# A change to a kernel

A Trainium2 kernel in raw Bass. Each change is traced through the code before it is run; then its result is given, and at the end why.

## The inputs

From the reference program:

~~~python
kernel_name = 'mk_adj_resnorm_d2_adj_r2_af69b3'
_drawn_inputs = setup_inputs
def setup_inputs(seed: int=0):
    np.random.seed(seed)
    _w = jnp.asarray
    def _rec_inputs():
        import jax
        import jax.numpy as jnp
        _gk = jax.random.key(seed)
        x = -0.000929 + 1 * jax.random.normal(jax.random.fold_in(_gk, 1), (8, 2048, 64), jnp.float32)
        _a = jax.random.bernoulli(jax.random.fold_in(_gk, 2), 0.000976562, (8, 2048, 2048))
        _a = jnp.logical_or(_a, jnp.eye(2048, dtype=bool))
        _af = _a.astype(jnp.float32)
        _af = _af * jax.random.uniform(jax.random.fold_in(_gk, 3), (8, 2048, 2048), jnp.float32, 0.05, 1)
        adj = _af
        return (x, adj)
    x, adj = _rec_inputs()
    def _L0_gnn_setup():
        import jax, jax.numpy as jnp
        import numpy as np
        B, N, C, R = (4, 2048, 64, 16)
        EPS = 1e-12
        key = jax.random.key(seed)
        k_x, k_w, k_u = jax.random.split(key, 3)
        x = jax.random.normal(k_x, (B, N, C), dtype=jnp.float32)
        W = jax.random.uniform(k_w, (B, N, N), dtype=jnp.float32)
        U = 0.01 * jax.random.normal(k_u, (N, R), dtype=jnp.float32)
        w_scale = jnp.asarray(1.0, dtype=jnp.float32)
        return {'x': x, 'W': W, 'U': U, 'w_scale': w_scale}
    _L0_gnn_all = _L0_gnn_setup()
    _L0_gnn_in = {k: v for k, v in _L0_gnn_all.items() if k in ('U', 'w_scale')}
    del _L0_gnn_all
    def _L1_gnn_setup():
        import jax, jax.numpy as jnp
        import numpy as np
        key = jax.random.key(seed)
        k1, k2 = jax.random.split(key)
        B, N, D = (16, 1024, 64)
        nodes = jax.random.normal(k1, (B, N, D), dtype=jnp.float32)
        edges = jax.random.uniform(k2, (B, N, N), dtype=jnp.float32)
        return {'nodes': nodes, 'edges': edges}
    _L1_gnn_all = _L1_gnn_setup()
    _L1_gnn_in = {k: v for k, v in _L1_gnn_all.items() if k in ()}
    del _L1_gnn_all
    return {'x': x, 'adj': adj, 'L0_gnn_U': _L0_gnn_in['U'], 'L0_gnn_w_scale': _L0_gnn_in['w_scale']}
def setup_inputs(seed=0):
    import zlib
    import numpy as np
    out = dict(_drawn_inputs(seed))
    spreads = {}
    factors = {'L0_gnn_U': 64.0}
    for name, (base, spread) in spreads.items():
        noise = np.random.default_rng([zlib.crc32(name.encode()), seed]).standard_normal(out[name].shape)
        drawn = base * np.exp(spread * noise) if base else spread * noise
        out[name] = jnp.asarray(drawn.astype(out[name].dtype))
    for name, factor in factors.items():
        out[name] = (out[name] * factor).astype(out[name].dtype)
    return out
~~~

## The kernel

This version passes the check below. Lines that stand in the diff are not repeated here, as marked.

~~~python
from contextlib import ExitStack
import concourse.bass as bass
from concourse import mybir
ALU = mybir.AluOpType
ACT = mybir.ActivationFunctionType
F32 = mybir.dt.float32
BF16 = mybir.dt.bfloat16
AX = mybir.AxisListType
P = 128
B, N, C = 8, 2048, 64
R = 16
NB = N // P
G = 4
NG = NB // G
SW = G * P
EPS_DEG = 1e-12
EPS_LN = 1e-5
TERMS = 8
H, M, L = 0, 1, 2
STAT_PARTS = (H, M, H, M, L, H, L, M)
MOVE_PARTS = (H, H, M, M, H, L, M, L)
# ... lines 22 to 31 stand in the diff
    for _r in range(G):
# ... lines 33 to 38 stand in the diff
            return ctx.enter_context(nc.sbuf_tensor(name, shape, dt))
        def sem(name):
            return ctx.enter_context(nc.semaphore(name))
        w_sb = sb("w_sb", [P, NB, N])
# ... lines 43 to 50 stand in the diff
        pick = sb("pick", [P, 1])
        row_parts = sb("row_parts", [P, NB, NG])
        deg = sb("deg", [P, NB])
        d_sb = sb("d_sb", [P, NB])
        scaled_d = sb("scaled_d", [P, NB])
        w_low = sb("w_low", [P, NB])
        w_up = sb("w_up", [P, NB])
        denom = sb("denom", [P, NB])
        scale_sb = sb("scale_sb", [P, 1])
        minus_half = sb("minus_half", [P, NB])
        mean = sb("mean", [P, 2, G])
        var = sb("var", [P, 2, G])
        rstd = sb("rstd", [P, 2, G])
        acc = [ctx.enter_context(nc.psum_tensor(f"acc{c}", [P, SW], F32)) for c in range(NG)]
        ps_w = [ctx.enter_context(nc.psum_tensor(f"ps_w{i}", [P, SW], F32)) for i in range(2)]
        ps_a = [ctx.enter_context(nc.psum_tensor(f"ps_a{i}", [P, SW], F32)) for i in range(2)]
        x_res = k_sb[:, 0:NB * C].rearrange("p (n c) -> p n c", c=C)
        y_sb = k_sb[:, NB * C:NB * C + SW]
        t_sb = [k_sb[:, NB * C + SW + i * G * C:NB * C + SW + (i + 1) * G * C].rearrange("p (n c) -> p n c", c=C)
                for i in range(2)]
        def in_w(row, cols, dt=F32):
            ap = w_sb[:, row, 0:cols]
            return ap if dt == F32 else ap.bitcast(dt)
        u_nat = in_w(12, NB * R).rearrange("p (n r) -> p n r", r=R)
        u_rest = w_sb[:, 12, 512:512 + NB * R].rearrange("p (n r) -> p n r", r=R)
        u_part = [w_sb[:, 12, 1024 + 128 * i:1024 + 128 * (i + 1)].bitcast(BF16).rearrange("p (n r) -> p n r", r=R)
                  for i in range(3)]
        ident_b = w_sb[:, 12, 1536:1600].bitcast(BF16)
        cat_stat = in_w(13, NB * P // 2, BF16).rearrange("p (n g r) -> p n g r", g=TERMS, r=R)
        cat_move = in_w(14, NB * P // 2, BF16).rearrange("p (n g r) -> p n g r", g=TERMS, r=R)
        move_all = in_w(15, N // 2, BF16)
        small_in = sem("small_in")
        ident_made = sem("ident_made")
        const_made = sem("const_made")
        u_split = sem("u_split")
# ... lines 86 to 93 stand in the diff
        low_summed = sem("low_summed")
        v_ready = sem("v_ready")
        gate_ready = sem("gate_ready")
        wt_ready = sem("wt_ready")
        s_ready = sem("s_ready")
        wt_kept = sem("wt_kept")
        k_ready = sem("k_ready")
        acc0_zero = sem("acc0_zero")
        col_ready = sem("col_ready")
        col_out = sem("col_out")
        col_turned = sem("col_turned")
        deg_step = sem("deg_step")
        d_ready = sem("d_ready")
        z_ready = sem("z_ready")
        used_straight = sem("used_straight")
        kt_ready = sem("kt_ready")
        kt_kept = sem("kt_kept")
        up_summed = sem("up_summed")
        wu_ready = sem("wu_ready")
        wu_kept = sem("wu_kept")
        scratch_free = sem("scratch_free")
        y_ready = sem("y_ready")
        y_out = [sem(f"y_out{i}") for i in (1, 2)]
        yn_ready = [sem(f"yn_ready{i}") for i in (1, 2)]
        ln_step = [sem(f"ln_step{i}") for i in (1, 2)]
        var_ready = [sem(f"var_ready{i}") for i in (1, 2)]
        rstd_ready = [sem(f"rstd_ready{i}") for i in (1, 2)]
        ln_ready = [sem(f"ln_ready{i}") for i in (1, 2)]
        den_step = sem("den_step")
        freed = sem("freed")
        adj_v = adj.rearrange("b (n p) m -> b p n m", p=P)
        x_v = x.rearrange("b (n p) c -> b p n c", p=P)
        out_v = out.rearrange("b (n p) c -> b p n c", p=P)
        def first_col(i, j, r):
            return i * G + r if i == j else j * G
        def k_strip(i, j, r):
            w = (SW - P * r) if i == j else SW
            at = K_AT[(i, j, r)]
            return k_sb[:, at:at + w]
        def turned_cols(i, j, r):
            return (i * G + r + 1, G - 1 - r) if i == j else (j * G, G)
        def k_turned(i, j, r):
            w = turned_cols(i, j, r)[1] * P
            at = K_AT[(i, j, r)] + (P if i == j else 0)
            return k_sb[:, at:at + w]
        def pe_setup(pe):
            pe.wait_ge(u_split, 6 + 2 * TERMS)
            for n in range(2 * NB):
                if n >= 2:
                    pe.wait_ge(u_kept, n - 1)
                cat = (cat_stat if n < NB else cat_move)[:, n % NB, :, :].rearrange("p g r -> p (g r)")
                pe.matmul(ps_w[n % 2][:, 0:P], cat, ident_b, start=True, stop=True).then_inc(u_turned, 1)
            pe.wait_ge(u_kept, 2 * NB)
        def pe_p1_strip(pe, b, s):
            j, i, r = STRIPS[s]
            row = i * G + r
# ... lines 150 to 160 stand in the diff
            if s >= 2:
                pe.wait_ge(wt_kept, b * NS + s - 1)
            for q in range(blocks):
# ... lines 164 to 188 stand in the diff
            return [(j, r % 2, i * G + r, k_strip(i, j, r), (P * r if i == j else 0)) for r in range(G)]
        def turned(i, j):
            if i != j:
                at = K_AT[(i, j, 0)]
                quad = k_sb[:, at:at + G * SW].rearrange("p (r m) -> p r m", r=G)
                return [(i, q % 2, j * G + q, quad[:, :, q * P:(q + 1) * P], 0) for q in range(G)]
            found = []
            for r in range(G - 1):
                for q in range(r + 1, G):
                    at = K_AT[(i, i, r)] + (q - r) * P
                    found.append((i, q % 2, i * G + q, k_sb[:, at:at + P], r * P))
            return found
        def pe_products(pe, products, begun):
            for c, half, m, rhs, at in products:
                width = rhs.shape[-1] * (rhs.shape[1] if len(rhs.shape) == 3 else 1)
                mm = pe.matmul(acc[c][64 * half:64 * half + 64, at:at + width], z_sb[:, m, :], rhs,
                               start=(c, half) not in begun, stop=True, skip_group_check=True,
                               tile_position=(0, 64 * half))
                begun.add((c, half))
            return mm
        def pe_turn(pe, b, t):
            i, j, r = TURNS[t]
            c0, blocks = turned_cols(i, j, r)
            if t >= 2:
                pe.wait_ge(kt_kept, b * NT + t - 1)
            for q in range(blocks):
                m = pe.transpose(ps_a[t % 2][:, q * P:(q + 1) * P], k_turned(i, j, r)[:, q * P:(q + 1) * P], ident[:, :])
            m.then_inc(kt_ready, 1)
            if t >= 2:
                pe.wait_ge(wu_kept, b * NT + t - 1)
            for q in range(blocks):
                m = pe.transpose(ps_w[t % 2][:, q * P:(q + 1) * P], w_sb[:, i * G + r, (c0 + q) * P:(c0 + q + 1) * P],
                                 ident[:, :])
            m.then_inc(wu_ready, 1)
        def pe_yn(pe, b, ln, c):
            pe.wait_ge(y_out[ln], b * NG + c + 1)
            for q in range(G):
                m = pe.matmul(acc[c][:, q * C:(q + 1) * C], y_sb[:, q * P:(q + 1) * P], fold[:, :],
                              start=True, stop=True)
            m.then_inc(yn_ready[ln], 1)
        def pe_p2(pe, b):
            pe.wait_ge(wt_kept, b * NS + NS)
            pe.wait_ge(z_ready, b + 1)
# ... lines 232 to 239 stand in the diff
                if i == j:
                    m.then_inc(y_ready, 1)
            for s, (i, j) in enumerate(SUPERS):
                pe_products(pe, straight(i, j), begun).then_inc(used_straight, 1)
                turns = [t for t in range(NT) if TURNS[t][:2] == (i, j)]
                for t in turns[:2]:
                    pe_turn(pe, b, t)
                if s > 0:
# ... lines 248 to 256 stand in the diff
            return [(c, m % 2, m, w_sb[:, c * G:(c + 1) * G, m * P:(m + 1) * P], 0) for m, c in pairs]
        def pe_w1(pe, b3, b1):
            begun = set()
            strips = list(range(NS)) if b1 is not None else []
            by_j = [[s for s in strips if STRIPS[s][0] == j] for j in range(NG)]
            if b3 is not None:
                pe.wait_ge(wu_kept, b3 * NT + NT)
                for k in range(NG):
                    pe.wait_ge(ln_ready[0], b3 * NG + k + 1)
                    products = p3_products(k)
                    among = by_j[k - 2] if k >= 2 else []
                    share = -(-len(products) // (len(among) + 1))
                    for n in range(len(among) + 1):
                        part = products[n * share:(n + 1) * share]
                        if part:
                            m = pe_products(pe, part, begun)
                            if (n + 1) * share >= len(products):
                                m.then_inc(freed, 1)
                        if n < len(among):
                            pe_p1_strip(pe, b1, among[n])
                m = None
# ... lines 278 to 293 stand in the diff
                if n < NB:
                    dst = u_stat[:, n * P:(n + 1) * P]
                else:
# ... lines 297 to 304 stand in the diff
            j, i, r = STRIPS[s]
            w = ((j + 1) * G - first_col(i, j, r)) * P
            act.wait_ge(v_ready, b * NS + s + 1)
            act.activation(ps_a[s % 2][:, 0:w], ps_a[s % 2][:, 0:w], ACT.Sigmoid).then_inc(gate_ready, 1)
        def act_keep_wt(act, b, s):
            j, i, r = STRIPS[s]
            c0, row = first_col(i, j, r), i * G + r
            blocks = (j + 1) * G - c0
            act.wait_ge(s_ready, b * NS + s + 1)
            act.activation(w_sb[:, c0:c0 + blocks, row * P:(row + 1) * P],
                           ps_w[s % 2][:, 0:blocks * P].rearrange("p (q m) -> p q m", q=blocks),
                           ACT.Copy).then_inc(wt_kept, 1)
        def act_p1(act, b, js):
            for j in js:
                mine = [s for s in range(NS) if STRIPS[s][0] == j]
                act_row_sums(act, b, j)
                act_gate(act, b, mine[0])
                for s in mine:
                    if s + 1 in mine:
                        act_gate(act, b, s + 1)
                    act_keep_wt(act, b, s)
        def act_y_out(act, b, ln, c):
            if ln == 0:
                act.wait_ge(y_ready, b * NG + c + 1)
            else:
                act.wait_ge(freed, b * NG + NG)
            if c > 0:
                act.wait_ge(yn_ready[ln], b * NG + c)
            act.activation(y_sb, acc[c][:, :], ACT.Copy).then_inc(y_out[ln], 1)
        def act_p2(act, b):
            for t, (i, j, r) in enumerate(TURNS):
                act.wait_ge(used_straight, b * len(SUPERS) + SUPERS.index((i, j)) + 1)
# ... lines 337 to 345 stand in the diff
                    act_p1(act, b1, (0, 1))
                for c in range(NG):
                    act_y_out(act, b3, 1, c)
                if b1 is not None:
                    act_p1(act, b1, (2, 3))
            else:
                act_p1(act, b1, range(NG))
        def dve_setup(v):
            v.memset(ones[:, :], 1.0).then_inc(const_made, 1)
            v.memset(pick[:, :], 0.0).then_inc(const_made, 1)
            v.memset(row_parts[:, :, :], 0.0).then_inc(const_made, 1)
            v.memset(w_up[:, :], 0.0).then_inc(const_made, 1)
            v.memset(minus_half[:, :], -0.5).then_inc(const_made, 1)
            v.wait_ge(const_made, 2)
            for g in range(4):
                v.memset(pick[32 * g:32 * g + 1, :], 1.0).then_inc(const_made, 1)
            v.wait_ge(ident_made, 2)
            v.wait_ge(small_in, 32)
            v.tensor_copy(ident_b, ident[:, :]).then_inc(u_split, 1)
            v.tensor_tensor(fold[:, :], ident[:, 0:C], ident[:, C:P], ALU.add).then_inc(const_made, 1)
            v.tensor_copy(u_part[H], u_nat).then_inc(u_split, 1)
            v.wait_ge(u_split, 2)
            v.tensor_tensor(u_rest, u_nat, u_part[H], ALU.subtract).then_inc(u_split, 1)
            v.wait_ge(u_split, 3)
            v.tensor_copy(u_part[M], u_rest).then_inc(u_split, 1)
            v.wait_ge(u_split, 4)
            v.tensor_tensor(u_nat, u_rest, u_part[M], ALU.subtract).then_inc(u_split, 1)
            v.wait_ge(u_split, 5)
            v.tensor_copy(u_part[L], u_nat).then_inc(u_split, 1)
            v.wait_ge(u_split, 6)
# ... lines 376 to 406 stand in the diff
            v.wait_ge(deg_step, b * 8 + 5)
            v.tensor_tensor(deg[:, :], deg[:, :], denom[:, :], ALU.add).then_inc(deg_step, 1)
            v.wait_ge(deg_step, b * 8 + 6)
            v.tensor_scalar(deg[:, :], deg[:, :], EPS_DEG, None, ALU.max).then_inc(deg_step, 1)
            v.wait_ge(d_ready, b + 1)
            v.wait_ge(z_in, b * 16 + 16)
            v.tensor_scalar(scaled_d[:, :], d_sb[:, :], scale_sb[:, 0:1], None, ALU.mult).then_inc(deg_step, 1)
            v.tensor_tensor(z_sb[:, :, :], z_sb[:, :, :], d_sb[:, :].unsqueeze(2).to_broadcast([P, NB, C]),
                            ALU.mult).then_inc(z_ready, 1)
        def dve_p2(v, b):
            for t, (i, j, r) in enumerate(TURNS):
                c0, blocks = turned_cols(i, j, r)
                row = i * G + r
                if j == NG - 1 and i < NG - 1:
                    v.tensor_reduce(w_up[:, row:row + 1], w_sb[:, row, (i + 1) * SW:N], AX.X,
                                    ALU.add).then_inc(up_summed, 1)
# ... lines 423 to 429 stand in the diff
            return ap.unsqueeze(2).to_broadcast([P, G, C])
        LN_STEPS = (7, 10)
        def dve_ln_center(v, b, ln, c):
            t, mu, sq = t_sb[c % 2], mean[:, c % 2, :], acc[c][:, G * C:2 * G * C].rearrange("p (n c) -> p n c", c=C)
            yn = acc[c][:, 0:G * C].rearrange("p (n c) -> p n c", c=C)
            step = ln_step[ln]
            done = (b * NG + c) * LN_STEPS[ln]
            v.wait_ge(yn_ready[ln], b * NG + c + 1)
            if ln == 0:
                v.tensor_tensor(t, yn, wide(scaled_d[:, c * G:(c + 1) * G]), ALU.mult).then_inc(step, 1)
                if c == 0:
                    v.wait_ge(xres_in, b * 16 + 16)
                v.wait_ge(step, done + 1)
                v.tensor_tensor(t, t, chunk(x_res, c), ALU.add).then_inc(step, 1)
                done = done + 2
            else:
                v.tensor_tensor(t, yn, chunk(z_sb, c), ALU.add).then_inc(step, 1)
                v.wait_ge(step, done + 1)
                v.tensor_tensor(t, t, wide(denom[:, c * G:(c + 1) * G]), ALU.mult).then_inc(step, 1)
                v.wait_ge(step, done + 2)
                v.tensor_scalar(sq, t, 0.0, None, ALU.max).then_inc(step, 1)
                v.wait_ge(step, done + 3)
                v.scalar_tensor_tensor(out=t, in0=t, scalar=0.0, in1=sq, op0=ALU.min, op1=ALU.add).then_inc(step, 1)
                v.wait_ge(step, done + 4)
                v.tensor_tensor(t, t, chunk(z_sb, c), ALU.add).then_inc(step, 1)
                done = done + 5
            v.wait_ge(step, done)
            v.tensor_reduce(mu, t, AX.X, ALU.add).then_inc(step, 1)
            v.wait_ge(step, done + 1)
            v.tensor_scalar(mu, mu, 1.0 / C, None, ALU.mult).then_inc(step, 1)
            v.wait_ge(step, done + 2)
            v.tensor_tensor(t, t, wide(mu), ALU.subtract).then_inc(step, 1)
            v.wait_ge(step, done + 3)
            v.tensor_tensor(sq, t, t, ALU.mult).then_inc(step, 1)
            v.wait_ge(step, done + 4)
            v.tensor_reduce(var[:, c % 2, :], sq, AX.X, ALU.add).then_inc(step, 1)
            v.wait_ge(step, done + 5)
            v.tensor_scalar(var[:, c % 2, :], var[:, c % 2, :], 1.0 / C, EPS_LN, ALU.mult, ALU.add)\
             .then_inc(var_ready[ln], 1)
            if ln == 1 and c == 0:
                v.memset(acc[0][:, :], 0.0).then_inc(acc0_zero, 1)
        def dve_ln_scale(v, b, ln, c):
# ... lines 472 to 485 stand in the diff
            v.wait_ge(den_step, b * 2 + 1)
# ... lines 487 to 509 stand in the diff
            g.affine_select(ident[:, :], ident[:, :], pattern=[[1, P]], compare_op=ALU.is_equal, fill=0.0,
                            base=0, channel_multiplier=-1).then_inc(ident_made, 1)
        def pool_d(g, b):
            g.wait_ge(deg_step, b * 8 + 7)
            g.tensor_tensor(d_sb[:, :], deg[:, :], minus_half[:, :], ALU.pow).then_inc(d_ready, 1)
        def pool_rstd(g, b, ln):
            for c in range(NG):
                g.wait_ge(var_ready[ln], b * NG + c + 1)
                if c >= 2:
                    g.wait_ge(ln_ready[ln], b * NG + c - 1)
# ... lines 520 to 558 stand in the diff
        @block.tensor
        def _(pe):
            pe_setup(pe)
            pe.wait_ge(const_made, 10)
            pe.wait_ge(ident_made, 2)
            pe_w1(pe, None, 0)
            pe_p2(pe, 0)
            with pe.Fori(0, B - 1, 1) as b:
                pe_w1(pe, b, b + 1)
                pe_p2(pe, b + 1)
            pe_w1(pe, B - 1, None)
        @block.scalar
        def _(act):
            act_setup(act)
            act_w1(act, None, 0)
            act_p2(act, 0)
            with act.Fori(0, B - 1, 1) as b:
                act_w1(act, b, b + 1)
                act_p2(act, b + 1)
            act_w1(act, B - 1, None)
        @block.vector
        def _(v):
# ... lines 581 to 591 stand in the diff
            pool_setup(g)
            pool_d(g, 0)
            pool_rstd(g, 0, 0)
            with g.Fori(0, B - 1, 1) as b:
                pool_rstd(g, b, 1)
                pool_d(g, b + 1)
                pool_rstd(g, b + 1, 0)
            pool_rstd(g, B - 1, 1)
        @block.sync
        def _(sp):
            sp.dma_start(u_nat, u.rearrange("(n p) r -> p n r", p=P)).then_inc(small_in, 16)
            sp.dma_start(scale_sb[:, :], w_scale.to_broadcast([P, 1])).then_inc(small_in, 16)
            sp_w1(sp, None, 0)
            sp_p2(sp, 0)
            with sp.Fori(0, B - 1, 1) as b:
                sp_w1(sp, b, b + 1)
# ... lines 608 to 613 stand in the diff
    from concourse import mybir as _mybir
    from concourse.bass_utils import run_bass_kernel_spmd as _run
    nc = _bacc.Bacc("TRN2", target_bir_lowering=False, num_devices=1)
    arrays, args = {}, []
    for name in ("x", "adj", "L0_gnn_U", "L0_gnn_w_scale"):
        a = _np.ascontiguousarray(inputs[name])
        if name == "L0_gnn_w_scale":
            a = a.reshape(1, 1)
        arrays[f"in_{name}"] = a
        args.append(nc.dram_tensor(f"in_{name}", a.shape, _mybir.dt.from_np(a.dtype), kind="ExternalInput").ap())
    args.append(nc.dram_tensor("out_x", (B, N, C), F32, kind="ExternalOutput").ap())
    args.append(nc.dram_tensor("u_scratch", (P, N), BF16, kind="Internal").ap())
    build(nc, *args)
    r = _run(nc, [arrays], core_ids=[0])
    return r.results[0]["out_x"]
~~~

## The check

Each version is built for the chip and then run in the instruction-level simulator with its race detector on. The run must end, and the outputs must be finite and agree with the reference within bounds. A version can fail by a data race, a semaphore race, a deadlock, NaN or inf, wrong values, a read of memory that it has not written, or a refusal by the build. The simulator fills memory that was never written with NaN and refuses most reads of bytes that still belong to an earlier tile.

## Change 1, to the kernel above

~~~diff
--- before.py
+++ after.py
@@ -22,10 +22,22 @@
 STRIPS = [(j, i, r) for j in range(NG) for i in range(j + 1) for r in range(G)]
 NS = len(STRIPS)
 STRIP_NO = {s: n for n, s in enumerate(STRIPS)}
+SUMS_AFTER = {}
+for _j in range(NG):
+    for _i in range(_j + 1):
+        _s = STRIP_NO[(_j, _i, G - 1)] + 2
+        if _j == 0:
+            _s = STRIP_NO[(2, 0, 2)]
+        if _j == 1:
+            _s = STRIP_NO[(2, 0, 3)] + 2 * _i
+        if _j == NG - 1 == _i:
+            continue
+        SUMS_AFTER.setdefault(_s, []).append((_i, _j))
+DEGREES_AFTER = [STRIP_NO[(3, 0, 0)], STRIP_NO[(3, 0, 2)], STRIP_NO[(3, 1, 0)]]
 SUPERS = [(i, j) for i in range(NG) for j in reversed(range(i, NG))]
 TURNS = [(i, j, r) for i, j in SUPERS for r in range(G) if not (i == j and r == G - 1)]
 NT = len(TURNS)
-TURN_NO = {s: n for n, s in enumerate(TURNS)}
+LAST_TURN = {(i, j): n for n, (i, j, r) in enumerate(TURNS)}
 K_AT = {}
 _at = 0
 for _i, _j in SUPERS:
@@ -33,6 +45,7 @@
         K_AT[(_i, _j, _r)] = _at
         _at += SW if _i != _j else SW - P * _r
 K_COLS = _at
+COL_OUTS = 2 * (NG - 1) + 1
 def build(nc, x, adj, u, w_scale, out, u_scratch):
     with ExitStack() as ctx:
         def sb(name, shape, dt=F32):
@@ -43,8 +56,8 @@
         k_sb = sb("k_sb", [P, K_COLS])
         z_sb = sb("z_sb", [P, NB, C])
         u_stat = sb("u_stat", [P, N], BF16)
-        u_move = sb("u_move", [P, SW], BF16)
-        colsum_sb = sb("colsum_sb", [P, SW // 2])
+        colsum_sb = sb("colsum_sb", [P, SW])
+        u_move = [colsum_sb[:, i * SW // 2:(i + 1) * SW // 2].bitcast(BF16) for i in range(2)]
         ident = sb("ident", [P, P])
         fold = sb("fold", [P, C])
         ones = sb("ones", [P, 32])
@@ -86,8 +99,9 @@
         u_turned = sem("u_turned")
         u_kept = sem("u_kept")
         u_stored = sem("u_stored")
-        w_in = [sem(f"w_in{j}") for j in range(NG)]
-        move_in = sem("move_in")
+        w_row = [sem(f"w_row{n}") for n in range(NB)]
+        w_col = {(i, j): sem(f"w_col{i}{j}") for j in range(NG) for i in range(j)}
+        move_in = [sem(f"move_in{i}") for i in range(2)]
         z_in = sem("z_in")
         xres_in = sem("xres_in")
         out_stored = sem("out_stored")
@@ -150,11 +164,11 @@
             c0 = first_col(i, j, r)
             blocks = (j + 1) * G - c0
             if (i, r) == (0, 0):
-                pe.wait_ge(move_in, b * 16 * NG + 16 * (j + 1))
+                pe.wait_ge(move_in[j % 2], b * 32 + 16 * (j // 2 + 1))
             if s >= 2:
                 pe.wait_ge(k_ready, b * NS + s - 1)
             off = (c0 - j * G) * P
-            pe.matmul(ps_a[s % 2][:, 0:blocks * P], u_stat[:, row * P:(row + 1) * P], u_move[:, off:SW],
+            pe.matmul(ps_a[s % 2][:, 0:blocks * P], u_stat[:, row * P:(row + 1) * P], u_move[j % 2][:, off:SW],
                       start=True, stop=True).then_inc(v_ready, 1)
             if (i, r) == (0, 0):
                 pe.wait_ge(low_summed, b * NB + (j + 1) * G)
@@ -164,25 +178,29 @@
                 t = pe.transpose(ps_w[s % 2][:, q * P:(q + 1) * P],
                                  w_sb[:, c0 + q, row * P:(row + 1) * P], ident[:, :])
             t.then_inc(wt_ready, 1)
-        def pe_colsum(pe, b3, b, j):
-            pe.wait_ge(k_ready, b * NS + STRIP_NO[(j, j, G - 1)] + 1)
-            if j == 0:
-                pe.wait_ge(acc0_zero, b + 1)
-            elif b3 is not None:
-                pe.wait_ge(var_ready[1], b3 * NG + j + 1)
-            for i in range(j + 1):
-                for r in range(G if i < j else G - 1):
-                    rhs = k_strip(i, j, r) if i < j else k_turned(i, j, r)
-                    c = 0 if i < j else (r + 1) * P
-                    m = pe.matmul(acc[j][32 * r:32 * r + 32, c:SW], ones[:, :], rhs,
-                                  start=(i == 0 and j > 0), stop=True, skip_group_check=True,
-                                  tile_position=(0, 32 * r))
-            m.then_inc(col_ready, 1)
+        def pe_colsum(pe, b3, b, i, j):
+            rows = G if i < j else G - 1
+            pe.wait_ge(k_ready, b * NS + STRIP_NO[(j, i, rows - 1)] + 1)
+            if i == 0:
+                if j == 0:
+                    pe.wait_ge(acc0_zero, b + 1)
+                elif b3 is not None:
+                    pe.wait_ge(var_ready[1], b3 * NG + j + 1)
+            for r in range(rows):
+                rhs = k_strip(i, j, r) if i < j else k_turned(i, j, r)
+                c = 0 if i < j else (r + 1) * P
+                m = pe.matmul(acc[j][32 * r:32 * r + 32, c:SW], ones[:, :], rhs,
+                              start=(i == 0 and j > 0), stop=True, skip_group_check=True,
+                              tile_position=(0, 32 * r))
+            if i == j:
+                m.then_inc(col_ready, 1)
         def pe_colturn(pe, b, j):
-            for h in range(2):
-                pe.wait_ge(col_out, b * 2 * NG + 2 * j + h + 1)
-                for q in range(2):
-                    m = pe.matmul(acc[j][:, 2 * h + q:2 * h + q + 1], colsum_sb[:, q * P:(q + 1) * P], pick[:, :],
+            parts = 2 if j < NG - 1 else 1
+            for h in range(parts):
+                pe.wait_ge(col_out, b * COL_OUTS + 2 * j + h + 1)
+                for q in range(G // parts):
+                    at = h * (G // parts) + q
+                    m = pe.matmul(acc[j][:, at:at + 1], colsum_sb[:, q * P:(q + 1) * P], pick[:, :],
                                   start=True, stop=True)
                 m.then_inc(col_turned, 1)
         def straight(i, j):
@@ -232,8 +250,7 @@
             begun = set()
             def finish(s):
                 i, j = SUPERS[s]
-                last = [t for t in range(NT) if TURNS[t][:2] == (i, j)][-1]
-                pe.wait_ge(kt_kept, b * NT + last + 1)
+                pe.wait_ge(kt_kept, b * NT + LAST_TURN[(i, j)] + 1)
                 m = pe_products(pe, turned(i, j), begun)
                 if s == 0:
                     m.then_inc(scratch_free, 1)
@@ -248,9 +265,10 @@
                     finish(s - 1)
                 for t in turns[2:]:
                     pe_turn(pe, b, t)
+                if s > 0 and SUPERS[s - 1] == (i - 1, i - 1):
+                    pe_yn(pe, b, 0, i - 1)
             finish(len(SUPERS) - 1)
-            for c in range(NG):
-                pe_yn(pe, b, 0, c)
+            pe_yn(pe, b, 0, NG - 1)
         def p3_products(k):
             pairs = [(m, c) for c in range(k + 1) for m in range(k * G, (k + 1) * G)]
             pairs += [(m, k) for m in range(k * G)]
@@ -278,16 +296,15 @@
                 for c in range(NG):
                     pe_yn(pe, b3, 1, c)
             if b1 is not None:
-                for j in range(NG):
-                    if b3 is None or j >= 2:
-                        for s in by_j[j]:
-                            pe_p1_strip(pe, b1, s)
-                    if j == 2:
-                        for k in range(3):
-                            pe_colsum(pe, b3, b1, k)
-                            pe_colturn(pe, b1, k)
-                pe_colsum(pe, b3, b1, 3)
-                pe_colturn(pe, b1, 3)
+                for s in range(0 if b3 is None else STRIP_NO[(2, 0, 0)], NS):
+                    pe_p1_strip(pe, b1, s)
+                    if s >= STRIP_NO[(2, 0, 2)]:
+                        for i, j in SUMS_AFTER.get(s, ()):
+                            pe_colsum(pe, b3, b1, i, j)
+                    if s - 1 in DEGREES_AFTER:
+                        pe_colturn(pe, b1, DEGREES_AFTER.index(s - 1))
+                pe_colsum(pe, b3, b1, NG - 1, NG - 1)
+                pe_colturn(pe, b1, NG - 1)
         def act_setup(act):
             for n in range(2 * NB):
                 act.wait_ge(u_turned, n + 1)
@@ -297,8 +314,8 @@
                     dst = move_all[:, (n - NB) * P:(n - NB + 1) * P]
                 act.activation(dst, ps_w[n % 2][:, 0:P], ACT.Copy).then_inc(u_kept, 1)
         def act_row_sums(act, b, j):
-            act.wait_ge(w_in[j], b * (16 if j == 0 else 32) + (16 if j == 0 else 32))
             for n in range(j * G, (j + 1) * G):
+                act.wait_ge(w_row[n], b * 16 + 16)
                 row = w_sb[:, n, 0:(j + 1) * SW]
                 act.activation(row, row, ACT.Copy, accum_out=w_low[:, n:n + 1]).then_inc(low_summed, 1)
         def act_gate(act, b, s):
@@ -337,9 +354,11 @@
                 act.wait_ge(kt_ready, b * NT + t + 1)
                 w = turned_cols(i, j, r)[1] * P
                 act.activation(k_turned(i, j, r), ps_a[t % 2][:, 0:w], ACT.Copy).then_inc(kt_kept, 1)
-            act.wait_ge(scratch_free, b + 1)
-            for c in range(NG):
-                act_y_out(act, b, 0, c)
+                if i > 0 and j == NG - 1 and r == 1:
+                    if i == 1:
+                        act.wait_ge(scratch_free, b + 1)
+                    act_y_out(act, b, 0, i - 1)
+            act_y_out(act, b, 0, NG - 1)
         def act_w1(act, b3, b1):
             if b3 is not None:
                 if b1 is not None:
@@ -376,31 +395,34 @@
             for g in range(TERMS):
                 v.tensor_copy(cat_stat[:, :, g, :], u_part[STAT_PARTS[g]]).then_inc(u_split, 1)
                 v.tensor_copy(cat_move[:, :, g, :], u_part[MOVE_PARTS[g]]).then_inc(u_split, 1)
-        def dve_p1_strip(v, b, s):
+        def dve_s_strip(v, b, s):
             j, i, r = STRIPS[s]
             c0, row = first_col(i, j, r), i * G + r
             blocks = (j + 1) * G - c0
+            if i < j and r == 0:
+                v.wait_ge(w_col[(i, j)], b * 16 + 16)
+            v.wait_ge(wt_ready, b * NS + s + 1)
+            v.tensor_tensor(k_strip(i, j, r), w_sb[:, row, c0 * P:(c0 + blocks) * P], ps_w[s % 2][:, 0:blocks * P],
+                            ALU.add).then_inc(s_ready, 1)
+        def dve_k_strip(v, b, s):
+            j, i, r = STRIPS[s]
             dst = k_strip(i, j, r)
-            v.wait_ge(wt_ready, b * NS + s + 1)
-            v.tensor_tensor(dst, w_sb[:, row, c0 * P:(c0 + blocks) * P], ps_w[s % 2][:, 0:blocks * P],
-                            ALU.add).then_inc(s_ready, 1)
             v.wait_ge(s_ready, b * NS + s + 1)
             v.wait_ge(gate_ready, b * NS + s + 1)
-            v.scalar_tensor_tensor(out=dst, in0=dst, scalar=0.5, in1=ps_a[s % 2][:, 0:blocks * P],
+            v.scalar_tensor_tensor(out=dst, in0=dst, scalar=0.5, in1=ps_a[s % 2][:, 0:dst.shape[-1]],
                                    op0=ALU.mult, op1=ALU.mult,
-                                   accum_out=row_parts[:, row, j:j + 1]).then_inc(k_ready, 1)
-        def dve_degrees(v, b, js):
-            for j in js:
-                for h in range(2):
-                    if h == 0:
-                        v.wait_ge(col_ready, b * NG + j + 1)
-                        if j > 0:
-                            v.wait_ge(col_turned, b * 2 * NG + 2 * j)
-                    else:
-                        v.wait_ge(col_turned, b * 2 * NG + 2 * j + 1)
-                    v.tensor_copy(colsum_sb[:, :], acc[j][:, h * SW // 2:(h + 1) * SW // 2]).then_inc(col_out, 1)
-                v.wait_ge(col_turned, b * 2 * NG + 2 * j + 2)
-                v.tensor_copy(deg[:, j * G:(j + 1) * G], acc[j][:, 0:G]).then_inc(deg_step, 1)
+                                   accum_out=row_parts[:, i * G + r, j:j + 1]).then_inc(k_ready, 1)
+        def dve_degrees(v, b, j):
+            parts = 2 if j < NG - 1 else 1
+            for h in range(parts):
+                if h == 0:
+                    v.wait_ge(col_ready, b * NG + j + 1)
+                if h > 0 or j > 0:
+                    v.wait_ge(col_turned, b * COL_OUTS + 2 * j + h)
+                w = SW // parts
+                v.tensor_copy(colsum_sb[:, 0:w], acc[j][:, h * w:(h + 1) * w]).then_inc(col_out, 1)
+            v.wait_ge(col_turned, b * COL_OUTS + 2 * j + parts)
+            v.tensor_copy(deg[:, j * G:(j + 1) * G], acc[j][:, 0:G]).then_inc(deg_step, 1)
         def dve_z(v, b):
             v.wait_ge(k_ready, b * NS + NS)
             v.tensor_reduce(denom[:, :], row_parts[:, :, :], AX.X, ALU.add).then_inc(deg_step, 1)
@@ -423,7 +445,15 @@
                     v.wait_ge(up_summed, b * (NB - G + 1) + row + 1)
                 v.wait_ge(wu_ready, b * NT + t + 1)
                 v.tensor_copy(w_sb[:, row, c0 * P:(c0 + blocks) * P], ps_w[t % 2][:, 0:blocks * P]).then_inc(wu_kept, 1)
-            v.tensor_tensor(denom[:, :], w_low[:, :], w_up[:, :], ALU.add).then_inc(up_summed, 1)
+                if t == LAST_TURN[(NG - 2, NG - 2)]:
+                    v.tensor_tensor(denom[:, :], w_low[:, :], w_up[:, :], ALU.add).then_inc(up_summed, 1)
+                if i > 0 and t == LAST_TURN[(i, NG - 1)]:
+                    dve_ln_center(v, b, 0, i - 1)
+                if 0 < i < NG - 1 and t == LAST_TURN[(i, NG - 1)] + 2:
+                    dve_ln_scale(v, b, 0, i - 1)
+            dve_ln_scale(v, b, 0, NG - 2)
+            dve_ln_center(v, b, 0, NG - 1)
+            dve_ln_scale(v, b, 0, NG - 1)
         def chunk(ap, c):
             return ap[:, c * G:(c + 1) * G, :]
         def wide(ap):
@@ -472,14 +502,14 @@
             v.wait_ge(rstd_ready[ln], b * NG + c + 1)
             dst = chunk(z_sb if ln == 0 else x_res, c)
             v.tensor_tensor(dst, t_sb[c % 2], wide(rstd[:, c % 2, :]), ALU.mult).then_inc(ln_ready[ln], 1)
-        def dve_ln(v, b, ln):
+        def dve_ln2(v, b):
             for c in range(NG):
                 if c >= 2:
-                    dve_ln_scale(v, b, ln, c - 2)
-                    v.wait_ge(ln_ready[ln], b * NG + c - 1)
-                dve_ln_center(v, b, ln, c)
-            dve_ln_scale(v, b, ln, NG - 2)
-            dve_ln_scale(v, b, ln, NG - 1)
+                    dve_ln_scale(v, b, 1, c - 2)
+                    v.wait_ge(ln_ready[1], b * NG + c - 1)
+                dve_ln_center(v, b, 1, c)
+            dve_ln_scale(v, b, 1, NG - 2)
+            dve_ln_scale(v, b, 1, NG - 1)
         def dve_denominator(v, b):
             v.wait_ge(up_summed, b * (NB - G + 1) + NB - G + 1)
             v.tensor_scalar(denom[:, :], denom[:, :], 1.0, None, ALU.add).then_inc(den_step, 1)
@@ -487,23 +517,27 @@
             v.reciprocal(denom[:, :], denom[:, :]).then_inc(den_step, 1)
             v.wait_ge(den_step, b * 2 + 2)
         def dve_w1(v, b3, b1):
-            if b1 is not None and b3 is not None:
-                for s in range(STRIP_NO[(2, 0, 0)]):
-                    dve_p1_strip(v, b1, s)
-            if b3 is not None:
+            if b3 is None:
+                v.memset(acc[0][:, :], 0.0).then_inc(acc0_zero, 1)
+            if b1 is None:
                 dve_denominator(v, b3)
-                dve_ln(v, b3, 1)
-            if b1 is not None:
-                if b3 is None:
-                    v.memset(acc[0][:, :], 0.0).then_inc(acc0_zero, 1)
-                for s in range(0 if b3 is None else STRIP_NO[(2, 0, 0)], NS):
-                    if s == STRIP_NO[(3, 0, 0)]:
-                        dve_degrees(v, b1, (0, 1, 2))
-                        if b3 is not None:
-                            v.wait_ge(out_stored, b3 * 16 + 16)
-                    dve_p1_strip(v, b1, s)
-                dve_degrees(v, b1, (3,))
-                dve_z(v, b1)
+                dve_ln2(v, b3)
+                return
+            for s in range(NS):
+                if s == STRIP_NO[(2, 0, 0)] and b3 is not None:
+                    dve_denominator(v, b3)
+                    dve_ln2(v, b3)
+                if s == STRIP_NO[(3, 0, 0)] and b3 is not None:
+                    v.wait_ge(out_stored, b3 * 16 + 16)
+                dve_s_strip(v, b1, s)
+                if s > 0:
+                    dve_k_strip(v, b1, s - 1)
+                for j in range(NG - 1):
+                    if s == DEGREES_AFTER[j]:
+                        dve_degrees(v, b1, j)
+            dve_k_strip(v, b1, NS - 1)
+            dve_degrees(v, b1, NG - 1)
+            dve_z(v, b1)
         def pool_setup(g):
             g.memset(ident[:, :], 1.0).then_inc(ident_made, 1)
             g.wait_ge(ident_made, 1)
@@ -520,39 +554,44 @@
                 g.tensor_tensor(rstd[:, c % 2, :], var[:, c % 2, :], minus_half[:, 0:G],
                                 ALU.pow).then_inc(rstd_ready[ln], 1)
         def sp_w(sp, b, j):
-            sp.dma_start(w_sb[:, j * G:(j + 1) * G, 0:(j + 1) * SW],
-                         adj_v[b, :, j * G:(j + 1) * G, 0:(j + 1) * SW]).then_inc(w_in[j], 16)
-            if j > 0:
-                sp.dma_start(w_sb[:, 0:j * G, j * SW:(j + 1) * SW],
-                             adj_v[b, :, 0:j * G, j * SW:(j + 1) * SW]).then_inc(w_in[j], 16)
+            for n in range(j * G, (j + 1) * G):
+                sp.dma_start(w_sb[:, n, 0:(j + 1) * SW], adj_v[b, :, n, 0:(j + 1) * SW]).then_inc(w_row[n], 16)
+            for i in range(j):
+                sp.dma_start(w_sb[:, i * G:(i + 1) * G, j * SW:(j + 1) * SW],
+                             adj_v[b, :, i * G:(i + 1) * G, j * SW:(j + 1) * SW]).then_inc(w_col[(i, j)], 16)
         def sp_move(sp, b, j):
-            if j > 0:
-                sp.wait_ge(v_ready, b * NS + STRIP_NO[(j, 0, 0)])
-            sp.dma_start(u_move[:, :], u_scratch[:, j * SW:(j + 1) * SW]).then_inc(move_in, 16)
+            sp.dma_start(u_move[j % 2], u_scratch[:, j * SW:(j + 1) * SW]).then_inc(move_in[j % 2], 16)
         def sp_w1(sp, b3, b1):
             if b3 is None:
-                for j in range(NG - 1):
+                for j in range(2):
                     sp_w(sp, b1, j)
                 sp.wait_ge(u_kept, 2 * NB)
                 sp.dma_start(u_scratch[:, :], move_all).then_inc(u_stored, 16)
                 sp.wait_ge(u_stored, 16)
-                sp_w(sp, b1, NG - 1)
+                for j in range(2):
+                    sp_move(sp, b1, j)
+                sp_w(sp, b1, 2)
+                for j in range(2, NG):
+                    sp.wait_ge(v_ready, STRIP_NO[(j - 1, 0, 0)])
+                    sp_move(sp, b1, j)
+                sp_w(sp, b1, 3)
                 sp.dma_start(z_sb[:, :, :], x_v[b1, :, :, :]).then_inc(z_in, 16)
+                return
+            if b1 is not None:
                 for j in range(NG):
-                    sp_move(sp, b1, j)
-                return
-            for j in range(NG):
-                if b1 is not None:
                     sp.wait_ge(freed, b3 * NG + j + 1)
                     sp_w(sp, b1, j)
-                    if j >= 1:
-                        sp_move(sp, b1, j - 1)
+                    if j >= 2:
+                        sp.wait_ge(v_ready, b1 * NS + STRIP_NO[(j - 1, 0, 0)])
+                        sp_move(sp, b1, j)
             sp.wait_ge(ln_ready[1], b3 * NG + NG)
             sp.dma_start(out_v[b3, :, :, :], x_res).then_inc(out_stored, 16)
             if b1 is not None:
                 sp.dma_start(z_sb[:, :, :], x_v[b1, :, :, :]).then_inc(z_in, 16)
-                sp_move(sp, b1, NG - 1)
         def sp_p2(sp, b):
+            sp.wait_ge(col_turned, b * COL_OUTS + COL_OUTS)
+            for j in range(2):
+                sp_move(sp, b, j)
             sp.wait_ge(scratch_free, b + 1)
             sp.dma_start(x_res, x_v[b, :, :, :]).then_inc(xres_in, 16)
         block = ctx.enter_context(nc.Block())
@@ -581,11 +620,9 @@
             dve_setup(v)
             dve_w1(v, None, 0)
             dve_p2(v, 0)
-            dve_ln(v, 0, 0)
             with v.Fori(0, B - 1, 1) as b:
                 dve_w1(v, b, b + 1)
                 dve_p2(v, b + 1)
-                dve_ln(v, b + 1, 0)
             dve_w1(v, B - 1, None)
         @block.gpsimd
         def _(g):
@@ -608,6 +645,8 @@
                 sp_p2(sp, b + 1)
             sp_w1(sp, B - 1, None)
             sp.wait_ge(out_stored, 16 * B)
+            for i in range(2):
+                sp.wait_ge(move_in[i], 32 * B + 16)
 def kernel(**inputs):
     import numpy as _np
     import concourse.bacc as _bacc
~~~

### Trace

1. The diff, in order.
   - Tables: SUMS_AFTER, DEGREES_AFTER, LAST_TURN and COL_OUTS = 7.
   - `colsum_sb` grows to 512 columns and its halves become `u_move[0/1]`.
   - Semaphores: 16 `w_row`, 6 `w_col`, 2 `move_in`.
   - PE: the column sums are split per (i,j) and spread over strips; colturn has one part for j=3; `pe_yn` of LN 0 moves into p2's loop for c=0..2.
   - ACT: per-row waits, and y_out inside the turns.
   - DVE: the strip is split into s and k, skewed by one; degrees are spread; `denom` and LN 0 move into the turns; `dve_ln2` is new.
   - SP: row DMAs, double-buffered moves, and moves 0/1 prefetched in p2.

2. Tables. Strips are j=0: 0-3, j=1: 4-11, j=2: 12-23, j=3: 24-39. SUMS_AFTER gives 14:(0,0), 15:(0,1), 17:(1,1),(0,2), 21:(1,2), 25:(2,2), 29:(0,3), 33:(1,3), 37:(2,3), and (3,3) after the loop. DEGREES_AFTER = 24, 26, 28. Every (i,j) occurs once, and `col_ready` rises in order j=0..3.

3. Space. Before, `u_move` took 1024 B and `colsum_sb` 1024 B; now `colsum_sb` alone takes 2048 B, so the total is unchanged. A 256-column F32 slice bitcast to BF16 gives the 512 columns the matmul and DMA need. The visible semaphores number about 70, below the 256 on the core, of which some are reserved.

4. Does the s/k skew deadlock? PE strip s waits `k_ready` s-1, so k(s-2), which DVE issues after s_strip(s-1). Its transposes wait for keep(s-2), which needs only `s_ready` s-1. DVE s_strip(s) needs PE strip s; k(s-1) needs gate(s-1), whose v was issued earlier. For s=0, 1 there is no k wait; for s=39, k(38) follows and k(39) closes the loop. At s=12 in the middle body, DVE holds k(11) back and runs `dve_ln2`. ACT's y_out follows keep(11), which needs `s_ready` 12, already given, and PE strip 11 needs only k(9). PE then runs `pe_yn`. No cycle.

5. Do the skewed buffers collide? k(s-1) reads `ps_a[(s-1)%2]` while gate(s) uses the other bank; PE refills the first only at strip s+1 after `k_ready` s. In `ps_w`, keep follows `s_ready` and PE follows `wt_kept`. Engines never meet in one bank.

6. Column-sum waits. (0,2) at 17 needs k_ready 16, so k(15), issued after s_strip(16). (2,2) at 25 needs k(22). (0,3) at 29 needs k_ready 28, so k(27), and DVE issues k(27) at s=28 before degrees(2). (3,3) needs k(38). For j>0 the i=0 matmul starts each quadrant over all 512 columns; later i accumulate. For j=0, acc[0] was zeroed and `acc0_zero` is awaited, so stale bits add onto zero, as the Trainium skill allows for a zero seed.

7. Degrees against colturn. After s=24 DVE copies half 0 and then waits col_turned 1. PE gives that after strip 25, which needs k_ready 24, given by k(23) before degrees(0). Degrees(1) at 26 meets colturn after 27, needing k(25): given. Degrees(2) is step 6. Values: j=1 waits col_turned 2 and 3, then 4; j=2 waits 4, 5, 6; j=3 waits 6 and then 7, with `col_out` 7. The total of 7 equals COL_OUTS. Half-1 data is at columns 256-511, while turned results land in 0-3, so nothing unread is lost.

8. Does `colsum_sb` overwrite a live `u_move`? Degrees 0-2 write columns 0:256, `u_move[0]`, last used by strip 23's v; DVE has seen wt_ready 25 by then, later in PE's order. j=3 uses columns 256:512. Degrees(3) writes all 512 after k(39). Moves 0/1 for the next batch wait for col_turned 7b+7, after the last PE read. Move 2 waits v_ready 4 and move 3 waits 12. Closed on every writer.

9. `move_in` values: each buffer receives two per batch, and the waits are 32b+16 and 32b+32. Buffer 0's two DMAs are separated by PE's wait and `v_ready`, so their increments cannot mix. At the end: 1 + 8 + 8 = 17 DMAs, 272 = 32*8+16.

10. Loads. The transposes of block row j follow `low_summed`, which follows each `w_row`. Off-diagonal DVE reads wait `w_col` at r=0; diagonal reads lie in row DMAs. In the first batch sp_w(2) leaves rows 12-15 alone, and sp_w(3) follows u_stored 16. In the middle body SP's v_ready wait for 4 comes after freed 3, with strips 0-3 fed by already issued rows; the wait for 12 follows sp_w(3). All satisfiable.

11. LN 0 inside p2. Is acc[c] final when ACT reads it? straight(i,j) targets acc[j] and turned(i,j) targets acc[i], so acc[c] ends at finish of (c,c), where `y_ready` rises. ACT reads it at turn (c+1,3,1); PE issues turns r=0,1, then finish(s-1), then r=2,3, then `pe_yn(c)`. PE turn r=3 needs only turn r=1 kept. DVE centers after the last turn of (c+1,3). No cycle; for c=2 row 3 has r=0..2 and the r=1 hook exists.

12. Is z_sb chunk c overwritten too soon? Its m values are used by straight(c,*) and turned(i,c), i<=c, all before `pe_yn(c)`. The scratch in K columns 0:2048 is exactly (0,3): ACT and SP wait `scratch_free`, and DVE's t_sb write follows `yn_ready`. In the next batch strip 24 waits for `out_stored` first.

13. The new p2 order drops the wait on `ln_ready` before center(c). Does center(2) overwrite t_sb[0] unsafely? scale(0) runs in turn (1,2,1); later DVE copies raise `wu_kept`, PE waits on those before pe_yn(2), and center(2) waits for yn_ready 3. DVE is strict FIFO by the Trainium skill, so those later increments cover scale(0)'s read. Pool's read of var[0] precedes rstd_ready 1, awaited by scale(0).

14. `denom` is formed at the last turn of (2,2), after all 12 `w_up` rows and the wait for row 12. The count is 13 per batch, which `dve_denominator` expects. Seven LN steps per center still hold.

15. Forecast: no fault found. The riskiest new access is degrees writing `colsum_sb[:, 0:w]` over `u_move`; DVE's wt_ready waits and SP's `col_turned, b * COL_OUTS + COL_OUTS` close it. The smaller residual risk is t_sb reuse in step 13, ordered through `wu_kept` and `yn_ready`. A pass is expected.

Verdict before the run: it passes the check (chance of passing: 86 in 100).

### Result

The version passed the check.

## Why change 1 passed

A near version deadlocked:

~~~text
DeadlockException: Deadlock detected!
simulate(): machine quiescent with 58 timeline(s) still parked — deadlock:
  core 0 I-2185: parked on SemWait { wait: SyncWait { sync_type: semaphore, id: 135, ant_name: Some("v_ready"), wait_mode: sem_ge_imm, wait_value: Some(16), wait_reg: None }, receive_overhead_ns: 8 }
  core 0 I-219: parked on SemWait { wait: SyncWait { sync_type: semaphore, id: 143, ant_name: Some("col_out"), wait_mode: sem_ge_imm, wait_value: Some(1), wait_reg: None }, receive_overhead_ns: 29 }
[cut]
~~~

From that version to this one:

~~~diff
--- before.py
+++ after.py
@@ -34,5 +34,5 @@
             continue
         SUMS_AFTER.setdefault(_s, []).append((_i, _j))
-DEGREES_AFTER = [STRIP_NO[(2, 2, 1)], STRIP_NO[(2, 2, 3)], STRIP_NO[(3, 1, 0)]]
+DEGREES_AFTER = [STRIP_NO[(3, 0, 0)], STRIP_NO[(3, 0, 2)], STRIP_NO[(3, 1, 0)]]
 SUPERS = [(i, j) for i in range(NG) for j in reversed(range(i, NG))]
 TURNS = [(i, j, r) for i, j in SUPERS for r in range(G) if not (i == j and r == G - 1)]
@@ -302,6 +302,6 @@
                         for i, j in SUMS_AFTER.get(s, ()):
                             pe_colsum(pe, b3, b1, i, j)
-                            if i == j:
-                                pe_colturn(pe, b1, j)
+                    if s - 1 in DEGREES_AFTER:
+                        pe_colturn(pe, b1, DEGREES_AFTER.index(s - 1))
                 pe_colsum(pe, b3, b1, NG - 1, NG - 1)
                 pe_colturn(pe, b1, NG - 1)
@@ -446,9 +446,10 @@
                 v.wait_ge(wu_ready, b * NT + t + 1)
                 v.tensor_copy(w_sb[:, row, c0 * P:(c0 + blocks) * P], ps_w[t % 2][:, 0:blocks * P]).then_inc(wu_kept, 1)
+                if t == LAST_TURN[(NG - 2, NG - 2)]:
+                    v.tensor_tensor(denom[:, :], w_low[:, :], w_up[:, :], ALU.add).then_inc(up_summed, 1)
                 if i > 0 and t == LAST_TURN[(i, NG - 1)]:
                     dve_ln_center(v, b, 0, i - 1)
                 if 0 < i < NG - 1 and t == LAST_TURN[(i, NG - 1)] + 2:
                     dve_ln_scale(v, b, 0, i - 1)
-            v.tensor_tensor(denom[:, :], w_low[:, :], w_up[:, :], ALU.add).then_inc(up_summed, 1)
             dve_ln_scale(v, b, 0, NG - 2)
             dve_ln_center(v, b, 0, NG - 1)
~~~

The place most likely to break is the two-way handshake over the column sums. DVE's `dve_degrees` waits `col_turned` from PE, and PE's `pe_colturn` waits `col_out` from DVE, while both must keep trading strips.

`if s - 1 in DEGREES_AFTER:` keeps it right. DVE runs degrees 0, 1 and 2 after strips 24, 26 and 28, and PE turns after strips 25, 27 and 29. Strip 25 needs `k_ready` 24, so k(23), which DVE issues at s=24 before `dve_degrees`. The pairs 26/27 and 28/29 work the same way through k(25) and k(27).

The near version called `pe_colturn(pe, b1, j)` directly behind the diagonal sum. (0,0) is summed after strip 14, so PE waited `col_out` 1 there. DVE would raise it only after strip 21, which needs PE strips 15 to 21. The message fits: one instruction is parked on `col_out` 1, and another on `v_ready` 16, the count strip 15 raises. That they are PE's turn and ACT's gate is likely; the message does not name the engines. The deciding rule comes from the code: each engine's waits must be met by work the other can reach without anything the waiting engine has still to issue. The moved `denom` add plays no part in this cycle.

The trace in hindsight. Step 7 decided it: DEGREES_AFTER of 24, 26, 28 against turns after 25, 27, 29, with `col_turned` waits of 1 and 2, then 2, 3, 4, then 4, 5, 6, then 6 and 7, equal to COL_OUTS. Steps 4 and 6 supply the k(23) and k(27) facts it needs. The recount of `move_in` also holds: 17 DMAs per buffer, 272. Step 13 names the `t_sb` doubt and closes it through `wu_kept` and `yn_ready`. The pass agrees with it and with step 8's `u_move` reuse in the simulator; nothing was run on a chip. Step 15 ranks `colsum_sb` over `u_move` as riskiest, while the near run shows the turn placement was the tighter spot.

To carry over. When a two-way handshake is spread into a loop where both engines also exchange strips, compare the iteration at which each side waits with the iteration at which the other issues the increment. Then check that the strip work between those two points does not depend on anything the blocked side has still to issue.
